# Zero-fill of DRAM buffers on the SP queue inside the edge aggregation: completion tracking with one semaphore per parity

A Trainium2 kernel in raw Bass, reviewed for correctness before it was run.

## The reference

~~~python
import numpy as np
import jax
import jax.numpy as jnp
def _softmax(x, axis=-1):
    return jax.nn.softmax(x, axis=axis)
def _gelu(x):
    return jax.nn.gelu(x, approximate=True)
def _silu(x):
    return jax.nn.silu(x)
def _sigmoid(x):
    return jax.nn.sigmoid(x)
def _layernorm(x, axis=-1, eps=1e-05):
    m = jnp.mean(x, axis=axis, keepdims=True)
    v = jnp.var(x, axis=axis, keepdims=True)
    return (x - m) / jnp.sqrt(v + eps)
def _scatter_add(tgt, idx, src, axis=0):
    return tgt.at[idx].add(src)
def _segment_sum(src, seg, n):
    return jax.ops.segment_sum(src, seg, n)
kernel_name = 'mk_gnn_ffn_d2_gnn_r8_84a425'
def setup_inputs(seed: int=0):
    np.random.seed(seed)
    _w = jnp.asarray
    def _rec_inputs():
        import jax
        import jax.numpy as jnp
        _gk = jax.random.key(seed)
        x = -0.0002117 + 1 * jax.random.normal(jax.random.fold_in(_gk, 1), (12500, 256), jnp.float32)
        src = jax.random.randint(jax.random.fold_in(_gk, 2), (200000,), 0, 12500, jnp.int32)
        dst = jax.random.randint(jax.random.fold_in(_gk, 3), (200000,), 0, 12500, jnp.int32)
        _o = jnp.argsort(dst, stable=True)
        src = src[_o]
        dst = dst[_o]
        edge_weight = jax.random.uniform(jax.random.fold_in(_gk, 13), (200000,), jnp.float32, 0.0, 1)
        return (x, src, dst, edge_weight)
    x, src, dst, edge_weight = _rec_inputs()
    def _L0_gnn_setup():
        import jax, jax.numpy as jnp
        import numpy as np
        N_NODES = 12500
        N_EDGES = 400000
        IN_FEATS = 256
        OUT_FEATS = 256
        key = jax.random.key(seed)
        k1, k2, k3, k4, k5, k6 = jax.random.split(key, 6)
        features = jax.random.normal(k1, (N_NODES, IN_FEATS), dtype=jnp.float32)
        edge_src = jax.random.randint(k2, (N_EDGES,), 0, N_NODES, dtype=jnp.int64)
        edge_dst = jnp.sort(jax.random.randint(k3, (N_EDGES,), 0, N_NODES, dtype=jnp.int64))
        edge_weight = jax.random.uniform(k4, (N_EDGES,), dtype=jnp.float32)
        bound = 1.0 / np.sqrt(IN_FEATS)
        W = jax.random.uniform(k5, (OUT_FEATS, IN_FEATS), dtype=jnp.float32, minval=-bound, maxval=bound)
        b = jax.random.uniform(k6, (OUT_FEATS,), dtype=jnp.float32, minval=-bound, maxval=bound)
        return {'features': features, 'edge_src': edge_src, 'edge_dst': edge_dst, 'edge_weight': edge_weight, 'W': W, 'b': b}
    _L0_gnn_all = _L0_gnn_setup()
    _L0_gnn_in = {k: v for k, v in _L0_gnn_all.items() if k in ('W', 'b')}
    del _L0_gnn_all
    def _L0_ffn_setup():
        import math
        import jax, jax.numpy as jnp
        import numpy as np
        CAPACITY_FACTOR = 1.25
        key = jax.random.key(seed)
        ks = jax.random.split(key, 5)
        B, L, D, F, E = (8, 1024, 256, 1024, 8)
        h = jax.random.normal(ks[0], (B, L, D), dtype=jnp.float32)
        gate_w = jax.random.normal(ks[1], (D, E), dtype=jnp.float32) * 0.02
        gate_b = jnp.zeros((E,), dtype=jnp.float32)
        w1 = jax.random.normal(ks[2], (E, D, F), dtype=jnp.float32) * (1.0 / math.sqrt(D))
        b1 = jnp.zeros((E, F), dtype=jnp.float32)
        w2 = jax.random.normal(ks[3], (E, F, D), dtype=jnp.float32) * (1.0 / math.sqrt(F))
        b2 = jnp.zeros((E, D), dtype=jnp.float32)
        return {'h': h, 'gate_w': gate_w, 'gate_b': gate_b, 'w1': w1, 'b1': b1, 'w2': w2, 'b2': b2}
    _L0_ffn_all = _L0_ffn_setup()
    _L0_ffn_in = {k: v for k, v in _L0_ffn_all.items() if k in ('gate_w', 'gate_b', 'w1', 'b1', 'w2', 'b2')}
    del _L0_ffn_all
    def _L1_gnn_setup():
        import jax, jax.numpy as jnp
        import numpy as np
        N = 12500
        NNZ = 400000
        IN_DIM = 256
        OUT_DIM = 256
        BN_EPS = 1e-05
        key = jax.random.key(seed)
        ks = jax.random.split(key, 6)
        x = jax.random.normal(ks[0], (N, IN_DIM), dtype=jnp.float32)
        A_indices = jax.random.randint(ks[1], (2, NNZ), 0, N, dtype=jnp.int64)
        A_values = jax.random.uniform(ks[2], (NNZ,), dtype=jnp.float32)
        W = jax.random.normal(ks[3], (IN_DIM, OUT_DIM), dtype=jnp.float32) / np.sqrt(IN_DIM)
        bias = jax.random.normal(ks[4], (OUT_DIM,), dtype=jnp.float32) * 0.02
        gamma = jnp.ones((OUT_DIM,), dtype=jnp.float32)
        beta = jnp.zeros((OUT_DIM,), dtype=jnp.float32)
        return {'x': x, 'A_indices': A_indices, 'A_values': A_values, 'A_shape': N, 'W': W, 'bias': bias, 'gamma': gamma, 'beta': beta}
    _L1_gnn_all = _L1_gnn_setup()
    _L1_gnn_in = {k: v for k, v in _L1_gnn_all.items() if k in ('W', 'bias', 'gamma', 'beta')}
    del _L1_gnn_all
    def _L1_ffn_setup():
        import jax, jax.numpy as jnp
        import numpy as np
        B, N, D = (16, 512, 256)
        NUM_EXPERTS, TOP_K, HEADS = (4, 2, 4)
        N_EDGES = 131072
        LN_EPS = 1e-05
        def _layernorm(x, g, b):
            mu = x.mean(-1, keepdims=True)
            var = ((x - mu) ** 2).mean(-1, keepdims=True)
            return (x - mu) * jax.lax.rsqrt(var + LN_EPS) * g + b
        def _forward(x, edge_index, W_gat, att_src, att_dst, b_gat, ln_gamma, ln_beta, W1, b1, W2, b2):
            Bc, Nc, Dc = x.shape
            M = Bc * Nc
            x_flat = x.reshape(M, Dc)
            h = (x_flat @ W_gat).reshape(M, HEADS, NUM_EXPERTS)
            loops = jnp.arange(M, dtype=edge_index.dtype)
            src = jnp.concatenate([edge_index[0], loops])
            dst = jnp.concatenate([edge_index[1], loops])
            a_src = (h * att_src).sum(-1)
            a_dst = (h * att_dst).sum(-1)
            e = jax.nn.leaky_relu(a_src[src] + a_dst[dst], negative_slope=0.2)
            e_max = jax.ops.segment_max(e, dst, num_segments=M)
            ee = jnp.exp(e - e_max[dst])
            denom = jax.ops.segment_sum(ee, dst, num_segments=M)
            alpha = ee / (denom[dst] + 1e-16)
            msg = h[src] * alpha[:, :, None]
            agg = jax.ops.segment_sum(msg, dst, num_segments=M).reshape(M, HEADS * NUM_EXPERTS) + b_gat
            scores = _layernorm(agg, ln_gamma, ln_beta).reshape(M, HEADS, NUM_EXPERTS).mean(1)
            scores = scores.reshape(Bc, Nc, NUM_EXPERTS)
            topk_s, topk_i = jax.lax.top_k(scores, TOP_K)
            w = jax.nn.softmax(topk_s, axis=-1)
            out = jnp.zeros_like(x)
            for ei in range(NUM_EXPERTS):
                g = jnp.where(topk_i == ei, w, 0.0).sum(-1)
                hh = jax.nn.gelu(x @ W1[ei] + b1[ei], approximate=False)
                out = out + g[..., None] * (hh @ W2[ei] + b2[ei])
            return out
        key = jax.random.key(seed)
        ks = jax.random.split(key, 8)
        s = 0.05
        return {'x': jax.random.normal(ks[0], (B, N, D), jnp.float32), 'W_gat': jax.random.normal(ks[1], (D, HEADS * NUM_EXPERTS), jnp.float32) * s, 'att_src': jax.random.normal(ks[2], (HEADS, NUM_EXPERTS), jnp.float32) * s, 'att_dst': jax.random.normal(ks[3], (HEADS, NUM_EXPERTS), jnp.float32) * s, 'b_gat': jnp.zeros((HEADS * NUM_EXPERTS,), jnp.float32), 'ln_gamma': jnp.ones((HEADS * NUM_EXPERTS,), jnp.float32), 'ln_beta': jnp.zeros((HEADS * NUM_EXPERTS,), jnp.float32), 'W1': jax.random.normal(ks[4], (NUM_EXPERTS, D, 2 * D), jnp.float32) * s, 'b1': jnp.zeros((NUM_EXPERTS, 2 * D), jnp.float32), 'W2': jax.random.normal(ks[5], (NUM_EXPERTS, 2 * D, D), jnp.float32) * s, 'b2': jnp.zeros((NUM_EXPERTS, D), jnp.float32), 'edge_index': jax.random.randint(ks[6], (2, N_EDGES), 0, B * N, jnp.int32)}
    _L1_ffn_all = _L1_ffn_setup()
    _L1_ffn_in = {k: v for k, v in _L1_ffn_all.items() if k in ('W_gat', 'att_src', 'att_dst', 'b_gat', 'ln_gamma', 'ln_beta', 'W1', 'b1', 'W2', 'b2', 'edge_index')}
    del _L1_ffn_all
    return {'x': x, 'src': src, 'dst': dst, 'edge_weight': edge_weight, 'L0_gnn_W': _L0_gnn_in['W'], 'L0_gnn_b': _L0_gnn_in['b'], 'L0_ffn_gate_w': _L0_ffn_in['gate_w'], 'L0_ffn_gate_b': _L0_ffn_in['gate_b'], 'L0_ffn_w1': _L0_ffn_in['w1'], 'L0_ffn_b1': _L0_ffn_in['b1'], 'L0_ffn_w2': _L0_ffn_in['w2'], 'L0_ffn_b2': _L0_ffn_in['b2'], 'L1_gnn_W': _L1_gnn_in['W'], 'L1_gnn_bias': _L1_gnn_in['bias'], 'L1_gnn_gamma': _L1_gnn_in['gamma'], 'L1_gnn_beta': _L1_gnn_in['beta'], 'L1_ffn_W_gat': _L1_ffn_in['W_gat'], 'L1_ffn_att_src': _L1_ffn_in['att_src'], 'L1_ffn_att_dst': _L1_ffn_in['att_dst'], 'L1_ffn_b_gat': _L1_ffn_in['b_gat'], 'L1_ffn_ln_gamma': _L1_ffn_in['ln_gamma'], 'L1_ffn_ln_beta': _L1_ffn_in['ln_beta'], 'L1_ffn_W1': _L1_ffn_in['W1'], 'L1_ffn_b1': _L1_ffn_in['b1'], 'L1_ffn_W2': _L1_ffn_in['W2'], 'L1_ffn_b2': _L1_ffn_in['b2'], 'L1_ffn_edge_index': _L1_ffn_in['edge_index']}
def reference(x, src, dst, edge_weight, L0_gnn_W, L0_gnn_b, L0_ffn_gate_w, L0_ffn_gate_b, L0_ffn_w1, L0_ffn_b1, L0_ffn_w2, L0_ffn_b2, L1_gnn_W, L1_gnn_bias, L1_gnn_gamma, L1_gnn_beta, L1_ffn_W_gat, L1_ffn_att_src, L1_ffn_att_dst, L1_ffn_b_gat, L1_ffn_ln_gamma, L1_ffn_ln_beta, L1_ffn_W1, L1_ffn_b1, L1_ffn_W2, L1_ffn_b2, L1_ffn_edge_index):
    import jax
    import jax.numpy as jnp
    def _L0_gnn_ref(features, edge_src, edge_dst, edge_weight, W, b):
        import jax, jax.numpy as jnp
        import numpy as np
        N_NODES = 12500
        N_EDGES = 400000
        IN_FEATS = 256
        OUT_FEATS = 256
        msgs = features[edge_src] * edge_weight[:, None]
        agg = jax.ops.segment_sum(msgs, edge_dst, num_segments=N_NODES, indices_are_sorted=True)
        return jnp.einsum('ni,oi->no', agg, W) + b
    def _L0_ffn_ref(h, gate_w, gate_b, w1, b1, w2, b2):
        import math
        import jax, jax.numpy as jnp
        import numpy as np
        CAPACITY_FACTOR = 1.25
        B, L, D = h.shape
        E = gate_w.shape[1]
        T = B * L
        C = max(1, math.ceil(CAPACITY_FACTOR * T / E))
        x = h.reshape(T, D)
        logits = x @ gate_w + gate_b
        probs = jax.nn.softmax(logits, axis=-1)
        idx = jnp.argmax(probs, axis=-1)
        prb = jnp.take_along_axis(probs, idx[:, None], axis=1)[:, 0]
        one_hot = jax.nn.one_hot(idx, E, dtype=jnp.float32)
        pos = (jnp.cumsum(one_hot, axis=0) * one_hot).sum(-1).astype(jnp.int32) - 1
        kept = pos < C
        pos_safe = jnp.where(kept, pos, C)
        buf = jnp.zeros((E, C, D), dtype=h.dtype).at[idx, pos_safe].set(x, mode='drop')
        hmid = jax.nn.relu(jnp.einsum('ecd,edf->ecf', buf, w1) + b1[:, None, :])
        ybuf = jnp.einsum('ecf,efd->ecd', hmid, w2) + b2[:, None, :]
        pos_g = jnp.minimum(pos, C - 1)
        y_tok = ybuf[idx, pos_g] * (prb * kept)[:, None]
        y = y_tok.reshape(B, L, D)
        y = jnp.nan_to_num(y, nan=0.0, posinf=10000.0, neginf=-10000.0)
        return y
    def _L1_gnn_ref(x, A_indices, A_values, A_shape, W, bias, gamma, beta):
        import jax, jax.numpy as jnp
        import numpy as np
        N = 12500
        NNZ = 400000
        IN_DIM = 256
        OUT_DIM = 256
        BN_EPS = 1e-05
        h = jnp.einsum('nd,df->nf', x, W)
        row, col = (A_indices[0], A_indices[1])
        gathered = A_values[:, None] * h[col]
        agg = jax.ops.segment_sum(gathered, row, num_segments=A_shape)
        h = agg + bias
        mean = jnp.mean(h, axis=0)
        var = jnp.mean(jnp.square(h - mean), axis=0)
        h = (h - mean) * jax.lax.rsqrt(var + BN_EPS) * gamma + beta
        return jax.nn.relu(h)
    def _L1_ffn_ref(x, W_gat, att_src, att_dst, b_gat, ln_gamma, ln_beta, W1, b1, W2, b2, edge_index):
        import jax, jax.numpy as jnp
        import numpy as np
        B, N, D = (16, 512, 256)
        NUM_EXPERTS, TOP_K, HEADS = (4, 2, 4)
        N_EDGES = 131072
        LN_EPS = 1e-05
        def _layernorm(x, g, b):
            mu = x.mean(-1, keepdims=True)
            var = ((x - mu) ** 2).mean(-1, keepdims=True)
            return (x - mu) * jax.lax.rsqrt(var + LN_EPS) * g + b
        def _forward(x, edge_index, W_gat, att_src, att_dst, b_gat, ln_gamma, ln_beta, W1, b1, W2, b2):
            Bc, Nc, Dc = x.shape
            M = Bc * Nc
            x_flat = x.reshape(M, Dc)
            h = (x_flat @ W_gat).reshape(M, HEADS, NUM_EXPERTS)
            loops = jnp.arange(M, dtype=edge_index.dtype)
            src = jnp.concatenate([edge_index[0], loops])
            dst = jnp.concatenate([edge_index[1], loops])
            a_src = (h * att_src).sum(-1)
            a_dst = (h * att_dst).sum(-1)
            e = jax.nn.leaky_relu(a_src[src] + a_dst[dst], negative_slope=0.2)
            e_max = jax.ops.segment_max(e, dst, num_segments=M)
            ee = jnp.exp(e - e_max[dst])
            denom = jax.ops.segment_sum(ee, dst, num_segments=M)
            alpha = ee / (denom[dst] + 1e-16)
            msg = h[src] * alpha[:, :, None]
            agg = jax.ops.segment_sum(msg, dst, num_segments=M).reshape(M, HEADS * NUM_EXPERTS) + b_gat
            scores = _layernorm(agg, ln_gamma, ln_beta).reshape(M, HEADS, NUM_EXPERTS).mean(1)
            scores = scores.reshape(Bc, Nc, NUM_EXPERTS)
            topk_s, topk_i = jax.lax.top_k(scores, TOP_K)
            w = jax.nn.softmax(topk_s, axis=-1)
            out = jnp.zeros_like(x)
            for ei in range(NUM_EXPERTS):
                g = jnp.where(topk_i == ei, w, 0.0).sum(-1)
                hh = jax.nn.gelu(x @ W1[ei] + b1[ei], approximate=False)
                out = out + g[..., None] * (hh @ W2[ei] + b2[ei])
            return out
        return _forward(x, edge_index, W_gat, att_src, att_dst, b_gat, ln_gamma, ln_beta, W1, b1, W2, b2)
    edge_index = jnp.stack([src, dst])
    x = x + _L0_gnn_ref(_layernorm(x, axis=-1), src, dst, edge_weight, L0_gnn_W, L0_gnn_b)
    x = x + _L0_ffn_ref(_layernorm(x, axis=-1)[None], L0_ffn_gate_w, L0_ffn_gate_b, L0_ffn_w1, L0_ffn_b1, L0_ffn_w2, L0_ffn_b2)[0]
    x = x + _L1_gnn_ref(_layernorm(x, axis=-1), edge_index, edge_weight, 12500, L1_gnn_W, L1_gnn_bias, L1_gnn_gamma, L1_gnn_beta)
    x = x + _L1_ffn_ref(_layernorm(x, axis=-1)[None], L1_ffn_W_gat, L1_ffn_att_src, L1_ffn_att_dst, L1_ffn_b_gat, L1_ffn_ln_gamma, L1_ffn_ln_beta, L1_ffn_W1, L1_ffn_b1, L1_ffn_W2, L1_ffn_b2, L1_ffn_edge_index)[0]
    return x
_drawn_inputs = setup_inputs
def setup_inputs(seed=0):
    import zlib
    import numpy as np
    out = dict(_drawn_inputs(seed))
    spreads = {'L0_ffn_gate_b': (0.0, 0.1),
     'L0_ffn_b1': (0.0, 0.508),
     'L0_ffn_b2': (0.0, 0.421),
     'L1_gnn_gamma': (1.0, 0.2),
     'L1_gnn_beta': (0.0, 0.1),
     'L1_ffn_b_gat': (0.0, 0.1),
     'L1_ffn_ln_gamma': (1.0, 0.2),
     'L1_ffn_ln_beta': (0.0, 0.1),
     'L1_ffn_b1': (0.0, 0.1),
     'L1_ffn_b2': (0.0, 0.1)}
    factors = {'L1_gnn_bias': 64.0, 'L1_ffn_att_dst': 9.001}
    for name, (base, spread) in spreads.items():
        noise = np.random.default_rng([zlib.crc32(name.encode()), seed]).standard_normal(out[name].shape)
        drawn = base * np.exp(spread * noise) if base else spread * noise
        out[name] = jnp.asarray(drawn.astype(out[name].dtype))
    for name, factor in factors.items():
        out[name] = (out[name] * factor).astype(out[name].dtype)
    return out
~~~

## The kernel before

This version failed with a semaphore race:

~~~text
SemaphoreRace: SP (I-2844) waits for semaphore $139 cleared_2837 >= 16, which can be met by SP (I-2841) (incremented it to 16) and also by SP (I-2842) (incremented it to 32): on hardware the wait may pass after either.
~~~

Parts that the change does not touch are left out, as marked.

~~~python
import concourse.bass as bass
from concourse import mybir
from contextlib import ExitStack
from collections import namedtuple
F32, I32, BF16, U16 = mybir.dt.float32, mybir.dt.int32, mybir.dt.bfloat16, mybir.dt.uint16
ALU, ACT, AX = mybir.AluOpType, mybir.ActivationFunctionType, mybir.AxisListType
P = 128
N, D = 12500, 256
TILES = -(-N // P)
NPAD = TILES * P
BUCKETS = TILES + 1
GROUP = 7
GROUPS = TILES // GROUP
EDGES, GEDGES = 200000, 131072
LANES = 16
HALF = LANES // 2
BANKS, RING = 8, 4
ECH = -(-(-(-EDGES // P)) // LANES) * LANES
GCH = GEDGES // P
EROWS = -(-ECH // P) * P
EPAIRS = -(-(-(-EDGES // P) + TILES) // LANES) * LANES
GPAIRS = -(-(GCH + TILES) // LANES) * LANES
EBLK, GBLK = -(-EPAIRS // P), -(-GPAIRS // P)
EXPERTS, CAP, HID = 8, -(-5 * N // (4 * 8)), 1024
SLOTS = 2048
GEXP, GHID, HEADS = 4, 512, 4
LN_EPS = BN_EPS = 1e-5
# ... lines 28 to 34 left out
class Stage:
    def __init__(self, nc):
        self.nc, self.ctx, self.sems = nc, ExitStack(), []
    def sb(self, name, shape, dt):
        return self.ctx.enter_context(self.nc.sbuf_tensor(f"{name}_{self.nc.next_id()}", shape, dt))
    def ps(self, name, shape, dt=F32):
        return self.ctx.enter_context(self.nc.psum_tensor(f"{name}_{self.nc.next_id()}", shape, dt))
    def sem(self, name):
        s = self.nc.alloc_semaphore(f"{name}_{self.nc.next_id()}")
# ... lines 44 to 53 left out
class Chain:
    def __init__(self, eng, sem, base=0, once=None):
        self.eng, self.sem, self.base, self.n, self.once = eng, sem, base, 0, once
    def __call__(self, *instructions):
        for ins in instructions:
            ins.then_inc(self.sem, 1)
        self.n += len(instructions)
        if self.once is None:
            self.eng.wait_ge(self.sem, self.base + self.n)
# ... lines 63 to 68 left out
def load_tiles(nc, eng, q, first, regs):
    for four in range(0, len(regs), 4):
        eng.reg_load(regs[four:four + 4], q.tile[0:1, bass.ds(first + four, 4)])
    return [nc.s_assert_within(eng.snap(r), 0, BUCKETS - 1, skip_runtime_bounds_check_because="a tile counts buckets begun before a pair, of which the first is left out")
            for r in regs]
def bc(ap, n, axis=2):
    a = ap.unsqueeze(axis)
    shape = list(a.shape)
    shape[axis] = n
    return a.to_broadcast(shape)
def constants(nc, k):
    with Stage(nc) as s, nc.Block() as block:
        done = s.sem("constants_done")
        @block.gpsimd
        def _(pool):
# ... lines 84 to 99 left out
            link(nc.gpsimd.memset(k.eps[:, :], LN_EPS))
            nc.gpsimd.memset(k.zero[:, :], 0.0).then_inc(done, 1)
def layer_norm_in(nc, k, x, agg, table):
    xv = x.rearrange("(g j p) d -> g p j d", j=GROUP, p=P)
    tv = table[0:NPAD, :].rearrange("(g j p) d -> g p j d", j=GROUP, p=P)
    with Stage(nc) as s:
# ... lines 106 to 113 left out
        stored = [s.sem(f"stored{h}") for h in range(2)]
        var_done, std_done, normed, chain, turned, copied, multiplied, made, zeros, offset = (s.sem(n) for n in (
            "var_done", "std_done", "normed", "chain", "turned", "copied", "multiplied", "made", "zeros", "offset"))
        rows = lambda g: slice(g * GROUP, (g + 1) * GROUP)
        with nc.Block() as block:
            @block.sync
            def _(sp):
                for g in range(GROUPS):
                    sp.dma_start(agg[:, rows(g), :], xv[g, :, :, :]).then_inc(loaded[g], 16)
                sp.dma_start(table[NPAD:NPAD + P, :], k.zero[:, 0:D]).then_inc(zeros, 16)
                for g in range(GROUPS):
                    sp.wait_ge(made, (g + 1) * GROUP)
# ... lines 126 to 156 left out
            def _(pe):
# ... lines 158 to 165 left out
                for t in range(TILES):
# ... lines 167 to 171 left out
                    for c in range(2):
                        ins = nc.tensor.matmul(out_ps[t % 2][:, 0:D], xt[t % 2][:, c, :], k.w0t[:, c, :], start=c == 0, stop=c == 1)
                    ins.then_inc(multiplied, 1)
            @block.scalar
            def _(act):
# ... lines 177 to 179 left out
                def turn(t):
                    act.wait_ge(turned, t + 1)
                    if t >= 2:
                        act.wait_ge(multiplied, t - 1)
                    nc.scalar.activation(xt[t % 2][:, :, :], xt_ps[t % 2][:, :, :], ACT.Copy).then_inc(copied, 1)
                root(0)
                root(1)
                turn(0)
                for t in range(TILES):
# ... lines 189 to 191 left out
                    if j == 3 and 2 <= g + 1 < GROUPS:
                        root(g + 1)
                    act.wait_ge(multiplied, t + 1)
                    if j == 0 and g >= 2:
                        act.wait_ge(stored[g % 2], g // 2 * 16)
                    nc.scalar.activation(res[g % 2][:, j, :], out_ps[t % 2][:, 0:D], ACT.Copy).then_inc(made, 1)
class Planner:
    def __init__(self, s, parts, per, sums=None):
        B = BUCKETS
# ... lines 201 to 264 left out
E_FREE, G_FREE = 11, 10
KEY_BIAS, FIELD = 3 << 28, (1 << 14) - 1
# ... lines 267 to 281 left out
class Sorter:
# ... lines 283 to 298 left out
    def phase(self, phase):
        return self.steps.index(("flip", phase)) if phase <= self.free + 7 else len(self.steps)
    def piece(self, q):
        at = slice(q % (self.n // 512) * 512, q % (self.n // 512) * 512 + 512)
        return q * 512 < self.n, at
def sort_loads(sp, w, high, low, weight, packed):
    flat = lambda v: v.rearrange("r e -> (r e)").rearrange("(p n) -> p n", p=P)
    count = high.shape[0]
    sp.dma_start(w.key[0][:, 0:count].bitcast(I32), flat(high)).then_inc(packed, 16)
    sp.dma_start(w.key[1][:, 0:count].bitcast(I32), flat(low)).then_inc(packed, 16)
# ... lines 309 to 332 left out
    link = Chain(dve, w.chain, w.links[first])
    for i in range(first, last):
        step, by = w.steps[i]
        side = w.swaps[i] % 2
        key = w.key[side]
        if step == "flip" and by == 1:
            v = key[:, :].rearrange("p (m b d) -> p m b d", b=2, d=2)
            link(nc.vector.tensor_scalar(v[:, :, 1, :], v[:, :, 1, :], -1.0, None, ALU.mult))
        elif step == "flip" and by < w.free:
            v = key[:, :].rearrange("p (m a b d) -> p m a b d", a=2, b=2, d=1 << (by - 1))
            link(nc.vector.tensor_scalar(v[:, :, 0, 1, :], v[:, :, 0, 1, :], -1.0, None, ALU.mult))
            link(nc.vector.tensor_scalar(v[:, :, 1, 0, :], v[:, :, 1, 0, :], -1.0, None, ALU.mult))
        elif step == "flip" and by == w.free:
            link(nc.vector.tensor_scalar(key[:, 0:n // 2], key[:, 0:n // 2], sign[:, 0:1], None, ALU.mult))
            link(nc.vector.tensor_scalar(key[:, n // 2:n], key[:, n // 2:n], sign[:, 8:9], None, ALU.mult))
        elif step == "flip":
            link(nc.vector.tensor_scalar(key[:, :], key[:, :], sign[:, by - w.free:by - w.free + 1], None, ALU.mult))
        elif step == "turn":
            for q in range(w.pieces):
                is_key, at = w.piece(q)
                dve.wait_ge(w.turned, w.turns[i] * w.pieces + q + 1)
                link(nc.vector.tensor_copy((key if is_key else w.pay)[:, at], ps[q % 2]))
        else:
            a, b = (v[:, :].rearrange("p (m h d) -> p m h d", h=2, d=by) for v in (key, w.key[1 - side]))
            if w.weighted:
                m = w.mask[:, :].rearrange("p (m d) -> p m d", d=by)
                link(nc.vector.tensor_tensor(m, a[:, :, 0, :], a[:, :, 1, :], ALU.is_gt))
            link(nc.vector.tensor_tensor(b[:, :, 0, :], a[:, :, 0, :], a[:, :, 1, :], ALU.min))
            link(nc.vector.tensor_tensor(b[:, :, 1, :], a[:, :, 0, :], a[:, :, 1, :], ALU.max))
            if w.weighted:
                pay = w.pay[:, :].rearrange("p (m h d) -> p m h d", h=2, d=by)
                dve.wait_ge(w.held, w.swaps[i] + 1)
                link(nc.vector.copy_predicated(pay[:, :, 0, :], m, pay[:, :, 1, :]))
                link(nc.vector.copy_predicated(pay[:, :, 1, :], m, w.spare[:, :].rearrange("p (m d) -> p m d", d=by)))
    assert link.base + link.n == w.links[last]
def sort_holds(eng, copy, w, first, last):
    for i in range(first, last):
        step, by = w.steps[i]
        if step == "swap":
            if i:
                eng.wait_ge(w.chain, w.links[i])
            pay = w.pay[:, :].rearrange("p (m h d) -> p m h d", h=2, d=by)
            copy(w.spare[:, :].rearrange("p (m d) -> p m d", d=by), pay[:, :, 0, :]).then_inc(w.held, 1)
def sort_turn(nc, pe, k, w, i, ps):
    key = w.key[w.swaps[i] % 2]
    for q in range(w.pieces):
        is_key, at = w.piece(q)
        pe.wait_ge(w.chain, w.links[i] + max(0, q - 1))
        src = (key if is_key else w.pay)[:, at]
        for b in range(4):
            ins = nc.tensor.transpose(ps[q % 2][:, b * P:(b + 1) * P], src[:, b * P:(b + 1) * P], k.ident[:, :])
        ins.then_inc(w.turned, 1)
class Records:
    def __init__(self, s, w, plan, sums=None):
        self.parts, self.width = plan.chunks * P // w.n, 3 if w.weighted else 2
        self.high, self.rec = s.sb("high", [P, w.n], I32), s.sb("rec", [P, w.n, self.width], F32)
        self.chain, self.made, self.stored = s.sem("rec_chain"), s.sem("rec_made"), s.sem("rec_stored")
        self.plan, self.columns = plan, Planner(s, self.parts, w.n // P, sums)
def records_on_vector(nc, dve, k, w, r):
    link = Chain(dve, r.chain)
    side = w.swaps[-1] % 2
    bits, low = w.key[side][:, :].bitcast(I32), w.key[1 - side][:, :].bitcast(I32)
    link(nc.vector.tensor_scalar(r.high[:, :], bits, 14, FIELD, ALU.logical_shift_right, ALU.bitwise_and))
    link(nc.vector.tensor_scalar(low, bits, FIELD, None, ALU.bitwise_and))
    link(nc.vector.tensor_copy(r.rec[:, :, 1], r.high[:, :]))
    link(nc.vector.tensor_copy(r.rec[:, :, 0], low))
    if w.weighted:
        link(nc.vector.tensor_copy(r.rec[:, :, 2], w.pay[:, :]))
    dve.sem_inc(r.made, 1)
    plan_columns(nc, dve, link, k, r.columns, r.plan, r.high[0:r.parts, :].rearrange("p (c e) -> p c e", e=P))
def records_stored(sp, w, r, dest):
    sp.wait_ge(r.made, 1)
    sp.dma_start(dest.rearrange("(p n) f -> p (n f)", n=w.n), r.rec[0:r.parts, :, :].rearrange("p n f -> p (n f)")).then_inc(r.stored, 16)
    plan_store(sp, r.columns, r.plan)
    sp.wait_ge(r.stored, 16)
def pack_edges(nc, k, w, high, low):
    with Stage(nc) as s, nc.Block() as block:
        packed, chain = s.sem("packed"), s.sem("chain")
        @block.sync
        def _(sp):
            sort_loads(sp, w, high, low, None, packed)
        @block.vector
        def _(dve):
            sort_packs(nc, dve, Chain(dve, chain), k, w, high.shape[0], packed)
def write_records(nc, k, w, plan, dest):
    with Stage(nc) as s:
        r = Records(s, w, plan)
        with nc.Block() as block:
            @block.sync
            def _(sp):
                records_stored(sp, w, r, dest)
            @block.tensor
            def _(pe):
                plan_sums(nc, pe, k, r.columns)
            @block.vector
            def _(dve):
                records_on_vector(nc, dve, k, w, r)
def pair_arrays(nc, k, plan, q, sources):
    with Stage(nc) as s:
        nb = plan.blocks
        got = [s.sb(f"got{n}", [P, nb, r.shape[1]], r.tensor.dtype) for n, r in enumerate(sources.rows)]
        asf = s.sb("asf", [P, 2, 3, P], F32)
        turned = [s.ps(f"turned{n}", [P, 3, P]) for n in range(2)]
        gathered, made, transposed, copied, tiles = (s.sem(n) for n in ("gathered", "made", "transposed", "copied", "tiles"))
        nf = len(sources.fields)
        with nc.Block() as block:
            @block.gpsimd
            def _(pool):
                for b in range(nb):
                    for n, r in enumerate(sources.rows):
                        pool.indirect_dma_start(out=got[n][:, b, :], out_offset=None, in_=r,
                                                in_offset=bass.IndirectOffsetOnAxis(ap=plan.chunk[:, b:b + 1], axis=0)).then_inc(gathered, 16)
            @block.sync
            def _(sp):
                sp.dma_start(q.tile[0:1, 0:nb * P], plan.tiles.unsqueeze(0)).then_inc(tiles, 16)
                sp.wait_ge(tiles, 16)
            @block.vector
            def _(dve):
                dve.wait_ge(gathered, 16 * nb * len(sources.rows))
                for b in range(nb):
                    if b >= 2:
                        dve.wait_ge(transposed, nf * (b - 1))
                    for f, (n, first, step) in enumerate(sources.fields):
                        src = got[n][:, b, first:first + (P - 1) * step + 1:step]
                        if f == 0:
                            ins = nc.vector.tensor_scalar(asf[:, b % 2, f, :], src, plan.shift[:, b:b + 1], None, ALU.subtract)
                        else:
                            ins = nc.vector.tensor_copy(asf[:, b % 2, f, :], src)
                        ins.then_inc(made, 1)
                    dve.wait_ge(transposed, nf * (b + 1))
                    for f, dest in enumerate((q.place, q.row, q.weight)[:nf]):
                        nc.vector.tensor_copy(dest[:, b * P:(b + 1) * P], turned[b % 2][:, f, :]).then_inc(copied, 1)
            @block.tensor
            def _(pe):
                for b in range(nb):
                    if b >= 2:
                        pe.wait_ge(copied, nf * (b - 1))
                    for f in range(nf):
                        pe.wait_ge(made, nf * b + f + 1)
                        nc.tensor.transpose(turned[b % 2][:, f, :], asf[:, b % 2, f, :], k.ident[:, :]).then_inc(transposed, 1)
def aggregate_edges(nc, k, table, q, agg, begun, w, first, last, clear):
    groups = EPAIRS // BANKS
    SPAN = RING * BANKS
    share = lambda g: first + (last - first) * min(g, groups - 2) // (groups - 2)
    with Stage(nc) as s:
        rows = s.sb("rows", [P, SPAN, D], F32)
        spread = s.sb("spread", [P, 2 * BANKS, P], F32)
        part = s.ps("part", [P, BANKS, 512])
        sort_ps = [part[:, h, :] for h in range(2)]
        gathered = [s.sem(f"gathered{u}") for u in range(SPAN)]
        ready, spread_done, multiplied, added, cleared = (s.sem(n) for n in ("ready", "spread_done", "multiplied", "added", "cleared"))
        with nc.Block() as block:
            @block.sync
            def _(sp):
                n = 0
                for rows_out, width in clear:
                    v = rows_out.rearrange("(c p r) w -> c p (r w)", p=P, c=rows_out.shape[0] // P).rearrange("c p (r d) -> c p r d", d=width)
                    for c in range(v.shape[0]):
                        if n >= 2:
                            sp.wait_ge(cleared, 16 * (n - 1))
                        sp.dma_start(v[c, :, :, :], bc(k.zero[:, 0:width], v.shape[2], 1)).then_inc(cleared, 16)
                        n += 1
                if n:
                    sp.wait_ge(cleared, 16 * n)
            @block.gpsimd
            def _(pool):
                for p in range(EPAIRS):
                    u = p % SPAN
                    if p >= SPAN and u % BANKS == 0:
                        pool.wait_ge(multiplied, p - SPAN + BANKS)
                    pool.indirect_dma_start(out=rows[:, u, :], out_offset=None, in_=table,
                                            in_offset=bass.IndirectOffsetOnAxis(ap=q.row[:, p:p + 1], axis=0)).then_inc(gathered[u], 16)
            @block.vector
            def _(dve):
                def spread_weights(g):
                    if g >= 2:
                        dve.wait_ge(multiplied, (g - 1) * BANKS)
                    for u in range(BANKS):
                        p = g * BANKS + u
                        nc.vector.tensor_scalar(spread[:, p % (2 * BANKS), :], k.iota[:, :], q.place[:, p:p + 1],
                                                q.weight[:, p:p + 1], ALU.is_equal, ALU.mult).then_inc(spread_done, 1)
                regs = [dve.alloc_register(f"tile{n}_{nc.next_id()}") for n in range(4)]
                def add(g):
                    for u in range(BANKS):
                        p = g * BANKS + u
                        if u % 4 == 0:
                            tiles = load_tiles(nc, dve, q, p, regs)
                        dve.wait_ge(multiplied, p + 1)
                        if p:
                            dve.wait_ge(added, p)
                        sum_t = agg[:, bass.ds(tiles[u % 4], 1), :].rearrange("p o d -> p (o d)")
                        nc.vector.tensor_tensor(sum_t, sum_t, part[:, u, 0:D], ALU.add).then_inc(added, 1)
                if not begun:
                    nc.vector.memset(agg[:, :, :], 0.0).then_inc(ready, 1)
                    dve.wait_ge(ready, 1)
                spread_weights(0)
                for g in range(groups):
                    if g < groups - 1:
                        spread_weights(g + 1)
                    add(g)
                    sort_on_vector(nc, dve, w, share(g), share(g + 1), sort_ps)
            @block.tensor
            def _(pe):
                for p in range(EPAIRS):
                    u = p % SPAN
                    pe.wait_ge(spread_done, p + 1)
                    if p >= BANKS:
                        pe.wait_ge(added, p - BANKS + 1)
                    pe.wait_ge(gathered[u], p // SPAN * 16 + 16)
                    nc.tensor.matmul(part[:, p % BANKS, 0:D], spread[:, p % (2 * BANKS), :], rows[:, u, :], start=True, stop=True).then_inc(multiplied, 1)
                    if p % BANKS == BANKS - 1:
                        g = p // BANKS
                        for i in range(share(g), share(g + 1)):
                            if w.steps[i][0] == "turn":
                                pe.wait_ge(added, p + 1)
                                sort_turn(nc, pe, k, w, i, sort_ps)
                                pe.wait_ge(w.chain, w.links[i + 1])
            if w.weighted:
                @block.scalar
                def _(act):
                    sort_holds(act, lambda out, src: nc.scalar.activation(out, src, ACT.Copy), w, first, last)
def turn_weights(nc, k, pairs):
    with Stage(nc) as s:
        nat = s.sb("nat", [P, 2, D], F32)
        turned = [s.ps(f"turned{n}", [P, P]) for n in range(2)]
        loaded, transposed, copied = s.sem("loaded"), s.sem("transposed"), s.sem("copied")
        with nc.Block() as block:
            @block.sync
            def _(sp):
                for n, (w, _) in enumerate(pairs):
                    if n:
                        sp.wait_ge(transposed, 4 * n)
                    sp.dma_start(nat[:, :, :], w.rearrange("(c p) i -> p c i", p=P)).then_inc(loaded, 16)
            @block.tensor
            def _(pe):
                for m in range(4 * len(pairs)):
                    c, i = m % 4 // 2, m % 2
                    pe.wait_ge(loaded, 16 * (m // 4 + 1))
                    if m >= 2:
                        pe.wait_ge(copied, m - 1)
                    nc.tensor.transpose(turned[m % 2][:, :], nat[:, c, i * P:(i + 1) * P], k.ident[:, :]).then_inc(transposed, 1)
            @block.vector
            def _(dve):
                for m in range(4 * len(pairs)):
                    c, i = m % 4 // 2, m % 2
                    dve.wait_ge(transposed, m + 1)
                    nc.vector.tensor_copy(pairs[m // 4][1][:, i, c * P:(c + 1) * P], turned[m % 2][:, :]).then_inc(copied, 1)
def load_small(nc, k, loads):
    with Stage(nc) as s, nc.Block() as block:
        loaded = s.sem("loaded")
        @block.sync
        def _(sp):
            for sbuf, dram in loads:
                sp.dma_start(sbuf, dram).then_inc(loaded, 16)
            sp.wait_ge(loaded, 16 * len(loads))
def update_nodes(nc, k, head, x_old, x_new, f_new, w, width, bias, result):
    rows = lambda v: v[0:NPAD, :].rearrange("(g j p) d -> g p j d", j=GROUP, p=P)
    at = lambda v, g: v[bass.ds(g, 1), :, :, :].rearrange("o p j d -> (o p) j d")
    xo, xn = rows(x_old), rows(x_new)
    fn = rows(f_new) if f_new is not None else None
    res_dram = rows(result) if width == D else None
    PT = 2 * GROUP
    NH = {"experts": 8, "batch_norm": 3}[head.kind]
    PER = 2 * (NH + 3 * GROUP + 1)
    with Stage(nc) as s:
        x = [s.sb(f"x{h}", [P, GROUP, D], F32) for h in range(2)]
        f = [s.sb(f"f{h}", [P, GROUP, D], F32) for h in range(2)]
        part = s.sb("part", [P, GROUP, D], F32) if head.kind != "experts" else None
        xt = [s.sb(f"xt{n}", [P, 2, P], F32) for n in range(2)]
        res = s.sb("res", [P, 2, GROUP, D], F32) if width == D else None
        stats, mv = s.sb("stats", [P, GROUP, 6], F32), s.sb("mv", [P, GROUP, 2], F32)
        std, rstd = s.sb("std", [P, GROUP], F32), s.sb("rstd", [P, GROUP], F32)
        if head.kind == "experts":
            y = [s.sb(f"y{h}", [P, GROUP, D], F32) for h in range(2)]
            idx = s.sb("idx", [P, 2, GROUP], I32)
            clean, odd = s.sb("clean", [P, GROUP, D], F32), s.sb("odd", [P, GROUP, D], U16)
        xt_ps = [s.ps(f"xt_ps{n}", [P, 2, P]) for n in range(2)]
        tail_ps = [s.ps(f"tail_ps{n}", [P, D]) for n in range(2)]
        (go, x_done, f_done, chain, var_done, std_done, transposed, turned, tail_done,
         tail_used, staged, odd_go) = (s.sem(n) for n in (
             "go", "x_done", "f_done", "chain", "var_done", "std_done", "transposed", "turned", "tail_done",
             "tail_used", "staged", "odd_go"))
        loaded, x_stored, f_stored, r_stored, fetched = ([s.sem(f"{n}{h}") for h in range(2)] for n in (
            "loaded", "x_stored", "f_stored", "r_stored", "fetched"))
        turns = GROUPS // 2
        with nc.Block() as block:
            @block.sync
            def _(sp):
                sp.wait_ge(go, 1)
                def turn(i, again):
                    for h in range(2):
                        if again:
                            hold(sp, go, x_stored[h], i * 16)
                            hold(sp, go, f_done, (i * 2 + h - 1) * GROUP)
                        sp.dma_start(x[h][:, :, :], at(xo, i * 2 + h)).then_inc(loaded[h], 16)
                    for h in range(2):
                        hold(sp, go, x_done, i * 2 + h + 1)
                        sp.dma_start(at(xn, i * 2 + h), x[h][:, :, :]).then_inc(x_stored[h], 16)
                        if fn is not None:
                            hold(sp, go, f_done, (i * 2 + h + 1) * GROUP)
                            sp.dma_start(at(fn, i * 2 + h), f[h][:, :, :]).then_inc(f_stored[h], 16)
                        if res is not None:
                            hold(sp, go, tail_used, (i * 2 + h + 1) * GROUP + 2)
                            sp.dma_start(at(res_dram, i * 2 + h), res[:, h, :, :]).then_inc(r_stored[h], 16)
                turn(0, False)
                with sp.Fori(1, turns) as i:
                    turn(i, True)
                for h in range(2):
                    sp.wait_ge(x_stored[h], 16 * turns)
                    if fn is not None:
                        sp.wait_ge(f_stored[h], 16 * turns)
                    if res is not None:
                        sp.wait_ge(r_stored[h], 16 * turns)
            if head.kind == "experts":
# ... lines 647 to 662 left out
            def _(pe):
                pe.wait_ge(go, 1)
                with pe.Fori(0, turns) as i:
# ... lines 666 to 680 left out
                    for h in range(2):
                        for j in range(GROUP):
                            n = h * GROUP + j
                            multiply(f[h][:, j, :], f_done, i * 2 * GROUP + n + 1, w, tail_ps[n % 2][:, 0:width], tail_done,
                                     tail_used, i * 2 * GROUP + n + 1, bias)
                    assert m == PT
            @block.scalar
            def _(act):
# ... lines 689 to 691 left out
                def turn(i, again):
# ... lines 693 to 698 left out
                    for h in range(2):
                        act.wait_ge(var_done, i * 2 + h + 1)
                        nc.scalar.activation(std[:, :], mv[:, :, 1], ACT.Sqrt, bias=k.eps[:, :]).then_inc(std_done, 1)
                        for j in range(GROUP):
# ... lines 703 to 709 left out
                            else:
                                hold(act, go, tail_done, i * 2 * GROUP + n + 1)
                                nc.scalar.activation(result[:, bass.ds(i * 2 * GROUP + n, 1), :].rearrange("p o w -> p (o w)"),
                                                     tail_ps[n % 2][:, 0:width], ACT.Copy).then_inc(tail_used, 1)
                turn(0, False)
                with act.Fori(1, turns) as i:
# ... lines 716 to 765 left out
def update_first(nc, k, agg, x1, f1, logits):
    rows = lambda v: v[0:NPAD, :].rearrange("(g j p) d -> g p j d", j=GROUP, p=P)
    xv, fv = rows(x1), rows(f1)
    B = 3
    with Stage(nc) as s:
# ... lines 771 to 777 left out
        f_stored = [s.sem(f"f_stored{h}") for h in range(B)]
        var_done, std_done, normed, chain, turned, copied, multiplied, made = (s.sem(n) for n in (
            "var_done", "std_done", "normed", "chain", "turned", "copied", "multiplied", "made"))
        with nc.Block() as block:
            @block.sync
            def _(sp):
# ... lines 784 to 788 left out
                for h in range(B):
                    sp.wait_ge(f_stored[h], len(range(h, GROUPS, B)) * 16)
            @block.vector
            def _(dve):
# ... lines 793 to 811 left out
            def _(pe):
# ... lines 813 to 820 left out
                for t in range(TILES):
# ... lines 822 to 827 left out
                    for c in range(2):
                        ins = nc.tensor.matmul(out_ps[t % 2][:, 0:EXPERTS], xt[t % 2][:, c, :], k.gate_w[:, c, :], start=False, stop=c == 1)
                    ins.then_inc(multiplied, 1)
            @block.scalar
            def _(act):
# ... lines 833 to 835 left out
                def turn(t):
                    act.wait_ge(turned, t + 1)
                    if t >= 2:
                        act.wait_ge(multiplied, t - 1)
                    nc.scalar.activation(xt[t % 2][:, :, :], xt_ps[t % 2][:, :, :], ACT.Copy).then_inc(copied, 1)
                root(0)
                root(1)
                turn(0)
                for t in range(TILES):
# ... lines 845 to 847 left out
                    if j == 3 and 2 <= g + 1 < GROUPS:
                        root(g + 1)
                    act.wait_ge(multiplied, t + 1)
                    nc.scalar.activation(logits[:, t, :], out_ps[t % 2][:, 0:EXPERTS], ACT.Copy).then_inc(made, 1)
FLT_MAX = 3.4028234663852886e38
def route_tokens(nc, k, logits, send, fetch, scale):
    T, E = TILES, EXPERTS
# ... lines 855 to 968 left out
FILL = 0.8
def run_experts(nc, k, xbuf, w1, b1, w2, b2, ybuf, w, first, plan, dest):
    W, FC, BLOCKS = 512, HID // P, SLOTS // 512
    HB = 3
    xv = xbuf.rearrange("(g c p) d -> g p c d", p=P, c=4)
    yv = ybuf.rearrange("(g c p) d -> g p c d", p=P, c=4)
    NB = EXPERTS * BLOCKS
    last = len(w.steps)
    with Stage(nc) as s:
        w1s = [s.sb(f"w1s{n}", [P, 2, HID], F32) for n in range(2)]
# ... lines 979 to 1171 left out
def attention_table(nc, k, a, heads, mine, target, table):
    W = HEADS * GEXP
# ... lines 1174 to 1204 left out
def attend_maxima(nc, k, q, table, fetched, top):
    turns = GPAIRS // LANES
    W, S = HEADS * GEXP, 3 * HEADS
# ... lines 1208 to 1300 left out
def attend_self(nc, k, mine, target, top, parts, sums):
    W, T = HEADS * GEXP, TILES
# ... lines 1303 to 1335 left out
def attend_sums(nc, k, q, fetched, parts, sums):
    count, body = GPAIRS // HALF, 4
    W = HEADS * GEXP
    with Stage(nc) as s:
# ... lines 1340 to 1346 left out
        sum_ps = [s.ps(f"sum_ps{h}", [P, HALF, 64]) for h in range(2)]
        go, hot_done, widened, turned, copied, scored, chain, shifted, exped, valued, summed, added = (s.sem(n) for n in (
            "go", "hot_done", "widened", "turned", "copied", "scored", "chain", "shifted", "exped", "valued", "summed", "added"))
        PER = 4
        def groups(eng, step):
# ... lines 1352 to 1359 left out
        with nc.Block() as block:
            @block.vector
            def _(dve):
# ... lines 1363 to 1369 left out
                def back(g, h):
                    tiles = load_tiles(nc, dve, q, g * HALF, regs)
                    for u in range(HALF):
                        sum_t = sums[:, bass.ds(tiles[u], 1), u % 2, :].rearrange("p o w -> p (o w)")
                        if u == 0:
                            hold(dve, go, summed, g + 1)
                        dve.wait_ge(added, (g + 1) * HALF + u + 1)
                        nc.vector.tensor_tensor(sum_t, sum_t, sum_ps[h % 2][:, u, 0:W + HEADS], ALU.add).then_inc(added, 1)
                def step(g, h, ahead):
                    edges = fetched[:, bass.ds(g * HALF, HALF), :]
# ... lines 1380 to 1398 left out
                    for j in range(HEADS):
                        nc.vector.tensor_tensor(v[:, :, j * GEXP:(j + 1) * GEXP], edges[:, :, j * GEXP:(j + 1) * GEXP],
                                                bc(v[:, :, W + j], GEXP), ALU.mult).then_inc(valued, 1)
                dve.sem_inc(added, HALF + 2)
                dve.sem_inc(go, 1)
                for g in range(2):
# ... lines 1405 to 1428 left out
            def _(pe):
# ... lines 1430 to 1443 left out
                def step(g, h, ahead):
# ... lines 1445 to 1449 left out
                    pe.wait_ge(valued, g * HEADS + HEADS)
                    pe.wait_ge(added, g * HALF + 2)
                    for u in range(HALF):
                        ins = nc.tensor.matmul(sum_ps[h % 2][:, u, 0:W + HEADS], hot[:, h, u, :], val[:, h % 2, u, :], start=True, stop=True)
# ... lines 1454 to 1459 left out
def attention_gates(nc, k, a, sums, gate, chosen):
    W, T, E = HEADS * GEXP, TILES, GEXP
# ... lines 1462 to 1525 left out
PAIRS = [(i, j) for i in range(GEXP) for j in range(i + 1, GEXP)]
CLASSES = len(PAIRS)
GTILES = TILES + CLASSES - 1
GROW = 2 * D + 8
def route_pairs(nc, k, gate, chosen, send, both, tiles):
    T, C = TILES, CLASSES
# ... lines 1532 to 1590 left out
def send_pairs(nc, k, x, f, both, send, dest):
    view = lambda v: v[0:NPAD, :].rearrange("(g j p) d -> g p j d", j=GROUP, p=P)
    xv, fv = view(x), view(f)
    B = 3
    with Stage(nc) as s:
        rows = [s.sb(f"rows{h}", [P, GROUP, GROW], F32) for h in range(B)]
        loaded, sent = ([s.sem(f"{n}{h}") for h in range(B)] for n in ("loaded", "sent"))
        filled, cleared = s.sem("filled"), s.sem("cleared")
        with nc.Block() as block:
            @block.sync
# ... lines 1601 to 1608 left out
            def _(dve):
                for h in range(B):
                    nc.vector.memset(rows[h][:, :, 2 * D:GROW], 0.0).then_inc(cleared, 1)
                dve.wait_ge(cleared, B)
                for g in range(GROUPS):
                    h = g % B
# ... lines 1615 to 1618 left out
            def _(pool):
# ... lines 1620 to 1627 left out
                for h in range(B):
                    pool.wait_ge(sent[h], len(range(h, GROUPS, B)) * 16 * GROUP)
def run_gated_experts(nc, k, a, rows_in, tiles, out):
    FC, R = GHID // P, 4
    with Stage(nc) as s:
# ... lines 1633 to 1651 left out
        with nc.Block() as block:
# ... lines 1653 to 1756 left out
            def _(pool):
# ... lines 1758 to 1763 left out
                for h in range(R):
                    pool.wait_ge(sent[h], len(range(h, GTILES, R)) * 16)
def start_maxima(nc, k, mine, top):
    with Stage(nc) as s, nc.Block() as block:
# ... lines 1768 to 1777 left out
def program(nc, a, out, scratch):
    with ExitStack() as ctx:
        k = Kept()
        def const(name, shape, dt):
            return ctx.enter_context(nc.sbuf_tensor(name, shape, dt))
# ... lines 1783 to 1789 left out
        k.qcol = const("qcol", [P, EBLK], F32)
        k.zero = const("zero", [P, GROW // 2], F32)
        k.eps = const("eps", [P, 1], F32)
        constants(nc, k)
# ... lines 1794 to 1839 left out
        h1 = scratch("h1", [NPAD + P, D], F32)
        load_small(nc, k, [(h1[NPAD:NPAD + P, :], k.zero[:, 0:D])])
        update_nodes(nc, k, Routed(kind="experts", table=ybuf, rows=k.fetch, scale=k.scale), x1, x2, None,
                     k.w1g, D, None, h1)
        W = HEADS * GEXP
# ... lines 1845 to 1850 left out
        with Stage(nc) as s0:
            heads = s0.sb("heads", [P, TILES, W], F32)
            with Stage(nc) as s:
                agg = s.sb("agg1", [P, BUCKETS, D], F32)
                with Stage(nc) as s3:
                    by_dst = Sorter(s3, G_FREE, False)
                    pack_edges(nc, k, by_dst, a["gdst"], a["gsrc"])
                    with Stage(nc) as s2:
                        q = pair_buffers(s2, EBLK)
                        pair_arrays(nc, k, plans[1], q, by_source)
                        aggregate_edges(nc, k, h1, q, agg, False, by_dst, 0, len(by_dst.steps), [])
                    write_records(nc, k, by_dst, plans[2], sorted_g)
                with Stage(nc) as s2:
# ... lines 1864 to 1886 left out
def kernel(**inputs):
# ... lines 1888 to 1907 left out
    a = {n: nc.dram_tensor(f"in_{n}", v.shape, mybir.dt.from_np(v.dtype), kind="ExternalInput").ap() for n, v in arrays.items()}
    out = nc.dram_tensor("out_x", (NPAD, D), F32, kind="ExternalOutput").ap()
    def scratch(name, shape, dt):
        return nc.dram_tensor(name, shape, dt, kind="Internal").ap()
# ... lines 1912 to 1915 left out
~~~

## The change

While the edge aggregation gathers, multiplies and sorts, the otherwise idle SP queue fills later stages' DRAM buffers with zeros from `k.zero`, keeping at most two DMAs in flight. Each fill now signals one of two semaphores chosen by the parity of its running number. A fill waits for the previous fill of its own parity, and the block ends only when both semaphores have reached their totals.

~~~diff
--- before.py
+++ after.py
@@ -479,22 +479,24 @@
         spread = s.sb("spread", [P, 2 * BANKS, P], F32)
         part = s.ps("part", [P, BANKS, 512])
         sort_ps = [part[:, h, :] for h in range(2)]
         gathered = [s.sem(f"gathered{u}") for u in range(SPAN)]
-        ready, spread_done, multiplied, added, cleared = (s.sem(n) for n in ("ready", "spread_done", "multiplied", "added", "cleared"))
+        ready, spread_done, multiplied, added = (s.sem(n) for n in ("ready", "spread_done", "multiplied", "added"))
+        cleared = [s.sem(f"cleared{h}") for h in range(2)]
         with nc.Block() as block:
             @block.sync
             def _(sp):
                 n = 0
                 for rows_out, width in clear:
                     v = rows_out.rearrange("(c p r) w -> c p (r w)", p=P, c=rows_out.shape[0] // P).rearrange("c p (r d) -> c p r d", d=width)
                     for c in range(v.shape[0]):
                         if n >= 2:
-                            sp.wait_ge(cleared, 16 * (n - 1))
-                        sp.dma_start(v[c, :, :, :], bc(k.zero[:, 0:width], v.shape[2], 1)).then_inc(cleared, 16)
+                            sp.wait_ge(cleared[n % 2], n // 2 * 16)
+                        sp.dma_start(v[c, :, :, :], bc(k.zero[:, 0:width], v.shape[2], 1)).then_inc(cleared[n % 2], 16)
                         n += 1
                 if n:
-                    sp.wait_ge(cleared, 16 * n)
+                    for h in range(2):
+                        sp.wait_ge(cleared[h], len(range(h, n, 2)) * 16)
             @block.gpsimd
             def _(pool):
                 for p in range(EPAIRS):
                     u = p % SPAN
~~~

## The check

The check is the build for the chip, then a run in the instruction-level simulator with its race detector on. The run must end, and the outputs must be finite and agree with the reference within bounds. The ways it can end:

A. it passes
B. a data race: two accesses to the same memory (SBUF, PSUM or DRAM) that nothing orders, a PSUM bank conflict among them
C. a semaphore race: a wait that different increments can meet, or an increment or clear that is not ordered with a wait and can change what the wait sees
D. deadlock or hang: instructions wait on each other for ever, whether the build finds the cycle, the simulator stops, or the run times out
E. NaN or inf turns up in an output or on the way
F. wrong values: finite, but they differ from the reference by more than the check allows
G. a read of memory that was never written or still holds another tile's data, or an access out of bounds
H. the build refuses the kernel: no space, an operand or instruction that the hardware rules do not allow, or a check of the builder such as low-precision accumulation
I. the chip stops the program with an error

## The review, before the run

**The changed semaphores.** Fill `n` increments `cleared[n % 2]` by 16. Before it is issued, SP executes `sp.wait_ge(cleared[n % 2], n // 2 * 16)`.
- For n=2 the wait is `cleared[0] >= 16`, and only fill 0 has been issued on that semaphore.
- For n=3 it is `cleared[1] >= 16`, with only fill 1 issued.
- For n=4 it is `cleared[0] >= 32`. Fill 2 was issued only after 16 was seen, so only its increment can reach 32.
- In general a semaphore has one increment outstanding at a time, so every threshold has exactly one producer.

In the old version fills 0 and 1 were both outstanding on one semaphore at `>= 16`, which is what the message named. The DMA page of the Trainium skill asks for the same cure: one semaphore per in-flight slot, because two transfers sharing a count can meet each other's wait.

**Totals.** `len(range(h, n, 2)) * 16` counts the fills of parity h: for n=5 it gives 48 and 32. `n` is not reset between entries of `clear`, so parity stays consistent across buffers. With n=1 the second wait would be for 0 and passes at once. With an empty list, as in the call that passes `[]`, no wait is emitted. Both totals are awaited on SP before the block closes, so no increment is outstanding at stage exit.

**Names and resources.** The tuple now unpacks four names from four strings. `cleared` is used only in the SP function. One semaphore is added. The old one was number 139 and the last of its stage, so 140 should be free of the 256 limit.

**Fill addressing.** With `c = rows // P` and `p = P`, r is 1 in the first rearrange. The second splits a row into pieces of `width` elements, and `bc` repeats `k.zero[:, 0:width]` over them. Widths up to `GROW // 2` = 260 fit the tile. These lines are unchanged and already traced. Different fills write disjoint rows. The source is only read after `constants`.

**Gather ring.** There are 1664 pairs, 32 slots and one semaphore per slot. At p=32 the pool waits for `multiplied >= 8`, which frees slots 0 to 7. PE waits `p // SPAN * 16 + 16` before reading, so a slot's second gather is issued after its first was consumed.

**`spread`.** It has 16 columns. `spread_weights(g)` waits for `(g - 1) * BANKS`, so group g-2 has been multiplied. PE waits for `spread_done >= p + 1`.

**PSUM banks.** PE reuses a bank only after `added >= p - BANKS + 1`. DVE reads after `multiplied >= p + 1`. The sort borrows banks 0 and 1 only after `added >= p + 1` for the last pair of a group. PE then waits for `w.links[i + 1]` before it goes on to the next group's matmuls.

**Deadlock.** DVE does `spread_weights(g + 1)`, then `add(g)`, then its share of the sort. PE does the matmuls of g, then the turns of the same share. The orders match. There are 208 groups, and `share` reaches `last` at group 206. The SP fills wait on nothing but themselves.

**`sort_holds`.** ACT overwrites `spare` only after `w.links[i]`. DVE overwrites `pay` only after `w.held`. This is safe.

**Numerics.** The change touches only ordering. Values written and accumulation order are as before.

**Least trusted place.** The earlier run stopped at the third fill of this stage, so that run says nothing about what follows: routing, experts, attention and the pair stages, much of it not shown. A wait of the same loose kind could sit there. The visible ones (`turn_weights`, `load_small`, `pair_arrays`, the per-buffer `x_stored`, `f_stored` and `sent`) each use a total, a per-buffer semaphore or an ordered chain. The fill destinations are also chosen in hidden lines, though stages run in separate blocks, so a conflict would likely need a buffer already in use inside this one.

Chances: A 0.71, B 0.06, C 0.09, D 0.03, E 0.01, F 0.05, G 0.01, H 0.03, I 0.01.

Forecast: A

## The result

The version passed the check. It also gave the right result on a Trainium2 chip.

## Why

The one thing known to be wrong was the throttle on the zero fills. The earlier message says that the wait for `cleared` `>= 16` "can be met by SP (I-2841) (incremented it to 16) and also by SP (I-2842) (incremented it to 32)". Those are the first and second increments, so they come from fills 0 and 1. Of the old waits `16 * (n - 1)`, only n = 2 gives 16. Fills 0 and 1 were both issued without a wait, so at n = 2 both could be outstanding on one semaphore.

**New throttle.** Fill n increments `cleared[n % 2]` and first waits with `sp.wait_ge(cleared[n % 2], n // 2 * 16)`.
- At n = 2 the wait is `cleared[0] >= 16`, and only fill 0 has been issued on that semaphore.
- At n = 3 it is `cleared[1] >= 16`, and only fill 1 has been issued there.
- At n = 4 it is `cleared[0] >= 32`. Fill 2 was issued after 16 had been seen, so it alone can bring the count to 32.

SP runs these lines in order, so each semaphore has at most one increment outstanding and each threshold has one producer. Two fills can still be in flight, one per parity.

**Final wait.** `sp.wait_ge(cleared[h], len(range(h, n, 2)) * 16)` asks each semaphore for exactly its own total. With n = 5 that is 48 and 32. Because `n` runs on over all entries of `clear`, the parity does not restart at the next buffer.

**Slips that could have broken it (none was run).**
- Keeping `16 * (n - 1)` on the split semaphores would ask at n = 3 for `cleared[1] >= 32`. Only fill 1 precedes that wait on this semaphore, so SP would stop for ever.
- Waiting for `(n // 2 + 1) * 16` would count the fill that stands after the wait in the code, so the wait could not be met.
- Resetting `n` for each buffer would make the thresholds of the buffers after the first too low, and a wait could pass on an earlier buffer's count.
- A final wait on one parity only could leave the other parity's last fill unobserved at the end of the block.

**The rest of the stage did not change.** The gather ring has one semaphore per slot, and PE reads a slot after `pe.wait_ge(gathered[u], p // SPAN * 16 + 16)`. Pool refills a slot only after `pool.wait_ge(multiplied, p - SPAN + BANKS)`, which at p = 32 is 8, the eight matmuls that read slots 0 to 7. PE reuses a PSUM bank after `pe.wait_ge(added, p - BANKS + 1)`. The sort's use of banks 0 and 1 is bracketed by `pe.wait_ge(added, p + 1)` and `pe.wait_ge(w.chain, w.links[i + 1])`.

**Values.** Different fills of one buffer write different rows `v[c, :, :, :]` from the constant `k.zero`. The change alters when a fill starts and nothing that it writes.

**What is not settled.** The earlier run reported only the first fault, so the pass shows the later stages clean in this version without saying which of their waits is close to failing. Whether the old throttle would have spoiled any number was not run. Its total wait `16 * n` still covered every fill, so by the code an early pass would only have let later fills start sooner. Whether two fills in flight is the best limit was not run either.

## On a chip

By the Trainium skill's page "DMA: Bandwidth & Descriptors", a completion climbs as separate engines finish, so two transfers sharing a semaphore can together meet a wait meant for one. With one outstanding fill per semaphore the new code excludes that case for the fills, and this version was also seen to give the right result on a Trainium2 chip.

## The review in hindsight

The forecast was right. The step that decided it is the count by trips in the first section: "In general a semaphore has one increment outstanding at a time, so every threshold has exactly one producer." It was worked for n = 2, 3 and 4, and joined to the totals for n = 5, n = 1 and the empty list. That is the property whose absence the earlier message had reported.

The review also said correctly that the earlier run had shown nothing about stages after the third fill, and kept 0.09 for another semaphore race for that reason.

One step was thinner than it reads: "The old one was number 139 and the last of its stage, so 140 should be free of the 256 limit." The message gives the number 139 for `cleared`, but the lines printed do not show which numbers the allocator hands out next. The build settled it, not that argument.

## What to carry to other kernels

When a stream of DMAs is throttled to a depth of d, give each of the d in-flight slots its own semaphore; with a shared one, the Trainium skill's DMA page warns that a later transfer's increments can fill an earlier one's count. After such a split, recompute every threshold per slot, the closing total included, and write out the first few trips with the number of increments issued before each wait. A threshold carried over from the shared count may ask for increments that stand later in the code.
